# A change to a kernel

A Trainium2 kernel in Tile for eight cores. Each change is traced through the code before it is run; then its result is given, and at the end why.

## The inputs

From the reference program:

~~~python
kernel_name = 'mk_seq_postln_d1_jaxref_r8_39df27'
_drawn_inputs = setup_float32
def setup_float32(seed: int=0):
    np.random.seed(seed)
    _w = jnp.asarray
    def _L0_attn_setup():
        import jax, jax.numpy as jnp
        import numpy as np
        D_MODEL = 128
        NUM_HEADS = 16
        D_K = D_MODEL // NUM_HEADS
        ROPE_THETA = 10000.0
        def _apply_rope(t):
            S, dk = (t.shape[-2], t.shape[-1])
            inv_freq = 1.0 / ROPE_THETA ** (jnp.arange(0, dk, 2) / dk)
            angles = jnp.outer(jnp.arange(S), inv_freq)
            cos = jnp.repeat(jnp.cos(angles), 2, axis=-1).astype(t.dtype)
            sin = jnp.repeat(jnp.sin(angles), 2, axis=-1).astype(t.dtype)
            t_even = t[..., 0::2]
            t_odd = t[..., 1::2]
            t_rot = jnp.stack([-t_odd, t_even], axis=-1).reshape(t.shape)
            return t * cos + t_rot * sin
        key = jax.random.key(0)
        kx, kq, kk, kv, ko = jax.random.split(key, 5)
        B, S = (4, 256)
        std = (2.0 / (D_MODEL + D_MODEL)) ** 0.5
        def w(k):
            return jax.random.truncated_normal(k, -3.0, 3.0, (D_MODEL, D_MODEL), jnp.float32) * std
        return {'x': jax.random.normal(kx, (B, S, D_MODEL), jnp.float32), 'Wq': w(kq), 'Wk': w(kk), 'Wv': w(kv), 'Wo': w(ko)}
    _L0_attn_in = _L0_attn_setup()
    def _L0_ffn_setup():
        import jax, jax.numpy as jnp
        import numpy as np
        B, S, H, E, F = (2, 256, 128, 8, 512)
        key = jax.random.key(0)
        k1, k2, k3, k4 = jax.random.split(key, 4)
        h = jax.random.normal(k1, (B, S, H), dtype=jnp.float32)
        Wr = jax.random.normal(k2, (H, E), dtype=jnp.float32) / np.sqrt(H)
        W1 = jax.random.normal(k3, (E, H, F), dtype=jnp.float32) / np.sqrt(H)
        W2 = jax.random.normal(k4, (E, F, H), dtype=jnp.float32) / np.sqrt(F)
        return {'h': h, 'Wr': Wr, 'W1': W1, 'W2': W2}
    _L0_ffn_in = _L0_ffn_setup()
    _d = {'L0_attn_x': _L0_attn_in['x'], 'L0_attn_Wq': _L0_attn_in['Wq'], 'L0_attn_Wk': _L0_attn_in['Wk'], 'L0_attn_Wv': _L0_attn_in['Wv'], 'L0_attn_Wo': _L0_attn_in['Wo'], 'L0_ffn_Wr': _L0_ffn_in['Wr'], 'L0_ffn_W1': _L0_ffn_in['W1'], 'L0_ffn_W2': _L0_ffn_in['W2']}
    _x0 = _d['L0_attn_x']
    _d['L0_attn_x'] = jax.random.normal(jax.random.fold_in(jax.random.key(0), 1), (4, 1024, 128), dtype=_x0.dtype)
    del _x0
    return _d
def setup_float32(seed=0):
    import zlib
    import numpy as np
    out = dict(_drawn_inputs(seed))
    spreads = {}
    factors = {}
    for name, (base, spread) in spreads.items():
        noise = np.random.default_rng([zlib.crc32(name.encode()), seed]).standard_normal(out[name].shape)
        drawn = base * np.exp(spread * noise) if base else spread * noise
        out[name] = jnp.asarray(drawn.astype(out[name].dtype))
    for name, factor in factors.items():
        out[name] = (out[name] * factor).astype(out[name].dtype)
    return out
def setup_inputs():
    return {k: jnp.asarray(v).astype(jnp.bfloat16) for k, v in setup_float32(0).items()}
~~~

## The kernel

This version passes the check below. Lines that stand in the diff are not repeated here, as marked.

~~~python
import numpy as np
import ml_dtypes
# ... lines 3 to 50 stand in the diff
        tc.sbuf_pool(name="pp", bufs=4) as ppool,
        tc.psum_pool(name="psS", bufs=2) as psS,
        tc.psum_pool(name="psO", bufs=1) as psO,
        tc.psum_pool(name="psH", bufs=2) as psH,
        tc.psum_pool(name="psY", bufs=1) as psY,
# ... lines 56 to 306 stand in the diff
        ) as cc:
            for t in range(4):
                cc.remote_dma_broadcast_einops(
                    every[t][:], ot[t][:], remote_sem=cc.sems[t], repeat="R p f -> S p R f"
                )
# ... lines 312 to 317 stand in the diff
~~~

## The check

Each version is built for the chip and then run in the instruction-level simulator with its race detector on. The run must end, and the outputs must be finite and agree with the reference within bounds. A version can fail by a data race, a semaphore race, a deadlock, NaN or inf, wrong values, a read of memory that it has not written, or a refusal by the build. The simulator fills memory that was never written with NaN and refuses most reads of bytes that still belong to an earlier tile. Tile gives a tile its slot at its first write; tiles of one tag take their slots in the order in which the code first writes them, while other ready work may be reordered; a deadlock over slots is found when the kernel is built.

## Change 1, to the kernel above

~~~diff
--- before.py
+++ after.py
@@ -3,48 +3,50 @@
 from concourse import bass, mybir
 F32 = mybir.dt.float32
 BF = mybir.dt.bfloat16
-U32 = mybir.dt.uint32
+I32 = mybir.dt.int32
 A = mybir.AluOpType
 ACT = mybir.ActivationFunctionType
 X = mybir.AxisListType.X
+ET = mybir.EngineType
 S, D, H, DK, E, F = 1024, 128, 16, 8, 8, 512
 EPS = 1e-5
+SC = float(1.0 / np.sqrt(DK))
+BOUND = 60.0
+BOUND_BITS = int(np.float32(BOUND / SC).view(np.int32))
+NEG = -1e30
 def input_shard_spec():
     return {"L0_attn_x": (("core_a", "core_b"), None, None)}
 def _tables():
+    b = ml_dtypes.bfloat16
     inv = 1.0 / 10000.0 ** (np.arange(0, DK, 2) / DK)
     ang = np.outer(np.arange(S), inv)
-    cos = np.repeat(np.cos(ang), 2, axis=-1)
-    sin = np.repeat(np.sin(ang), 2, axis=-1)
-    cosT = np.tile(cos.T, (H, 1))
-    sinT = np.tile(sin.T, (H, 1))
-    tk = np.stack([cosT, sinT], axis=1)
+    cosT = np.tile(np.repeat(np.cos(ang), 2, axis=-1).T, (H, 1))
+    sinT = np.tile(np.repeat(np.sin(ang), 2, axis=-1).T, (H, 1))
+    rope = np.stack([np.stack([m.reshape(128, 4, 256)[:, t] for m in (cosT, sinT)], 1) for t in range(4)], 0)
     k = np.arange(128)[:, None]
     i = np.arange(64)[None, :]
-    own = np.zeros((2, 128, 2 * 512 + 64))
-    for c in range(2):
-        own[c, :, 0:512] = cosT[:, c::2]
-        own[c, :, 512:1024] = sinT[:, c::2]
-        own[c, :, 1024:1088] = np.where(2 * i + c >= k, 0.0, -1e5)
-    ident = np.eye(128)
-    hm = np.zeros((128, H, 128))
+    negm = np.stack([np.where(2 * i + c >= k, 0.0, NEG) for c in range(2)], 1)
+    q = np.arange(128)[:, None]
+    kk = np.arange(256)[None, :]
+    negq = np.stack([np.where(2 * q + c >= kk, 0.0, NEG) for c in range(2)], 1)
+    hm = np.zeros((128, H))
+    hm2 = np.zeros((128, H))
     for h in range(H):
-        hm[8 * h : 8 * h + 8, h, :] = 1.0
-    b = ml_dtypes.bfloat16
-    return tk.astype(b), own.astype(b), ident.astype(b), hm.astype(b)
+        hm[8 * h : 8 * h + 8, h] = 1.0
+        hm2[64 + h if h < 8 else h - 8, h] = 1.0
+    small = np.concatenate([np.eye(128), hm, negm.reshape(128, 128)], 1)
+    smallf = np.concatenate([np.eye(128), hm2], 1).astype(np.float32)
+    return rope.astype(b), small.astype(b), negq.astype(b), smallf
 def kernel(tc, ins, outs):
     nc = tc.nc
     x = ins["L0_attn_x"][0]
-    tk, own, ident, hm = _tables()
-    d_tk = nc.inline_tensor(tk, name="rope_k")
-    d_own = nc.inline_tensor(own, name="own_tabs")
-    d_id = nc.inline_tensor(ident, name="ident")
-    d_hm = nc.inline_tensor(hm, name="headmask")
-    d_idf = nc.inline_tensor(np.eye(128).astype(np.float32), name="identf")
-    pidp = nc.gpsimd.partition_id()
-    cpool = pidp % 2
-    pide = nc.tensor.partition_id()
-    cpe = pide % 2
+    rope, small, negq, smallf = _tables()
+    d_rope = nc.inline_tensor(rope, name="rope_tab")
+    d_small = nc.inline_tensor(small, name="small_tab")
+    d_negq = nc.inline_tensor(negq, name="negq_tab")
+    d_smallf = nc.inline_tensor(smallf, name="smallf_tab")
+    cpool = nc.gpsimd.partition_id() % 2
+    cpe = nc.tensor.partition_id() % 2
     with (
         tc.sbuf_pool(name="const", bufs=1) as cp,
         tc.sbuf_pool(name="work", bufs=2) as wp,
@@ -56,251 +58,418 @@
     ):
         x_sb = [cp.tile([128, 2, 128], BF, name=f"x_sb{t}") for t in range(4)]
         xv = x.rearrange("(t p c) d -> t p c d", t=4, c=2)
-        idb = cp.tile([128, 128], BF, name="idb")
+        smt = cp.tile([128, 272], BF, name="smt")
+        smf = cp.tile([128, 144], F32, name="smf")
         wq = cp.tile([128, 128], BF, name="wq")
         wk = cp.tile([128, 128], BF, name="wk")
         wv = cp.tile([128, 128], BF, name="wv")
         wo = cp.tile([128, 128], BF, name="wo")
         wr = cp.tile([128, E], BF, name="wr")
         wrf = cp.tile([128, E], F32, name="wrf")
-        idf = cp.tile([128, 128], F32, name="idf")
-        tkt = cp.tile([128, 2, 1024], BF, name="tkt")
-        ownt = cp.tile([128, 1088], BF, name="ownt")
-        hmt = cp.tile([128, H, 128], BF, name="hmt")
-        xo = cp.tile([128, 4, 128], BF, name="xo")
+        tab = [cp.tile([128, 2, 384], BF, name=f"tab{t}") for t in range(4)]
+        ngq = cp.tile([128, 2, 256], BF, name="ngq")
         w1 = cp.tile([128, E, 512], BF, name="w1")
         w2 = cp.tile([128, E, 4, 128], BF, name="w2")
+        idb = smt[:, 0:128]
+        hms = smt[:, 128:144]
+        idf = smf[:, 0:128]
+        hm2 = smf[:, 128:144]
         nc.sync.dma_start(out=x_sb[0][:], in_=xv[0])
         nc.scalar.dma_start(out=wk[:], in_=ins["L0_attn_Wk"][:, :])
-        nc.sync.dma_start(out=idb[:], in_=d_id[:, :])
+        nc.sync.dma_start(out=smt[:], in_=d_small[:, :])
         nc.scalar.dma_start(out=wq[:], in_=ins["L0_attn_Wq"][:, :])
-        nc.sync.dma_start(out=tkt[:], in_=d_tk[:, :, :])
-        nc.gpsimd.dma_start(
-            out=ownt[:], in_=d_own[bass.ds(cpool, 1), :, :].rearrange("o p f -> p (o f)")
-        )
+        nc.sync.dma_start(out=tab[0][:, :, 0:256], in_=d_rope[0])
         nc.sync.dma_start(out=x_sb[1][:], in_=xv[1])
+        nc.scalar.dma_start(out=wv[:], in_=ins["L0_attn_Wv"][:, :])
+        nc.sync.dma_start(out=tab[1][:, :, 0:256], in_=d_rope[1])
         nc.sync.dma_start(out=x_sb[2][:], in_=xv[2])
+        nc.sync.dma_start(out=tab[2][:, :, 0:256], in_=d_rope[2])
         nc.sync.dma_start(out=x_sb[3][:], in_=xv[3])
-        nc.scalar.dma_start(out=wv[:], in_=ins["L0_attn_Wv"][:, :])
-        nc.scalar.dma_start(out=hmt[:], in_=d_hm[:, :, :])
-        nc.gpsimd.dma_start(
-            out=xo[:],
-            in_=x.rearrange("(t p c) d -> p t c d", t=4, c=2)[:, :, bass.ds(cpool, 1), :].rearrange(
-                "p t o d -> p t (o d)"
-            ),
-        )
+        nc.sync.dma_start(out=tab[3][:, :, 0:256], in_=d_rope[3])
+        nc.sync.dma_start(out=ngq[:], in_=d_negq[:, :, :])
+        nc.sync.dma_start(out=smf[:], in_=d_smallf[:, :])
         nc.sync.dma_start(out=wo[:], in_=ins["L0_attn_Wo"][:, :])
         nc.sync.dma_start(out=wr[:], in_=ins["L0_ffn_Wr"][:, :])
-        nc.sync.dma_start(out=idf[:], in_=d_idf[:, :])
         nc.sync.dma_start(out=w1[:], in_=ins["L0_ffn_W1"].rearrange("e h f -> h e f"))
-        nc.sync.dma_start(out=w2[:], in_=ins["L0_ffn_W2"].rearrange("e (a p) h -> p e a h", p=128))
+        nc.sync.dma_start(out=w2[:], in_=ins["L0_ffn_W2"].rearrange("e (p a) h -> p e a h", a=4))
         kA = cp.tile([128, 1024], BF, name="kA")
         kB = cp.tile([128, 1024], BF, name="kB")
-        nc.gpsimd.memset(kA[64:128, :], 1.0)
-        nc.gpsimd.memset(kB[0:64, :], 1.0)
         vaug = cp.tile([128, 8, H, 9], BF, name="vaug")
-        nc.gpsimd.memset(vaug[:, :, :, 8:9], 1.0)
         pz = [cp.tile([128, H, 128], BF, name=f"pz{i}") for i in range(2)]
-        for i in range(2):
-            nc.gpsimd.memset(pz[i][:, :, 0:64], 0.0)
         wqr = cp.tile([128, 128], BF, name="wqr")
         wkr = cp.tile([128, 128], BF, name="wkr")
-        eps_t = cp.tile([128, 1], F32, name="eps_t")
         nhalf = cp.tile([128, 1], F32, name="nhalf")
-        nc.vector.memset(nhalf[:], -0.5)
-        for w, wrot in ((wk, wkr), (wq, wqr)):
-            a = w[:].rearrange("p (i two) -> p i two", two=2)
-            b = wrot[:].rearrange("p (i two) -> p i two", two=2)
-            nc.scalar.activation(b[:, :, 0:1], a[:, :, 1:2], ACT.Copy, scale=-1.0)
-            nc.scalar.activation(b[:, :, 1:2], a[:, :, 0:1], ACT.Copy)
-        nc.vector.tensor_copy(wrf[:], wr[:])
-        idbp = idb
+        e1 = cp.tile([128, 1], F32, name="e1")
+        negm = cp.tile([128, 64], BF, name="negm")
+        hmt = cp.tile([128, H, 128], BF, name="hmt")
+        dum = cp.tile([128, 512], BF, name="dum")
         xT = [cp.tile([128, 256], BF, name=f"xT{t}") for t in range(4)]
         qm = [cp.tile([128, H, 128], BF, name=f"qm{t}") for t in range(4)]
-        def setup(t):
+        am = [cp.tile([128, 3], F32, name=f"am{t}") for t in range(4)]
+        mk = [cp.tile([128, 1], F32, name=f"mk{t}") for t in range(4)]
+        flag = [cp.tile([1, 1], F32, name=f"flag{t}") for t in range(4)]
+        ot = [cp.tile([128, 128], BF, name=f"ot{t}") for t in range(4)]
+        every = [cp.tile([128, 8, 128], BF, name=f"every{t}") for t in range(4)]
+        def kq_step(t):
             pst = psH.tile([128, 2, 128], BF, name="pst", tag="h")
             for c in range(2):
-                nc.tensor.transpose(pst[:, c, :], x_sb[t][:, c, :], idbp[:])
-            nc.scalar.activation(xT[t][:].rearrange("d (n c) -> d c n", c=2), pst[:], ACT.Copy)
-            xn = xT[t][:]
-            psk = psS.tile([128, 1024], F32, name="psk", tag="s")
-            nc.tensor.matmul(psk[:, 0:256], wk[:], xn, start=True, stop=True)
-            nc.tensor.matmul(psk[:, 512:768], wkr[:], xn, start=True, stop=True)
-            t1 = wp.tile([128, 256], BF, name="t1")
-            t2 = wp.tile([128, 256], BF, name="t2")
+                nc.tensor.transpose(pst[:, c, :], x_sb[t][:, c, :], idb)
+            ev = nc.scalar.activation if t == 0 else None
+            if t == 0:
+                nc.scalar.activation(xT[t][:].rearrange("d (n c) -> d c n", c=2), pst[:], ACT.Copy)
+            else:
+                nc.vector.tensor_copy(xT[t][:].rearrange("d (n c) -> d c n", c=2), pst[:])
+        kqt = [None] * 4
+        def proj_step(t):
+            xq = xT[t][:, bass.ds(cpe, 128, step=2)]
+            p1 = psH.tile([128, 512], F32, name="p1", tag="h")
+            nc.tensor.matmul(p1[:, 0:256], wk[:], xT[t][:], start=True, stop=True)
+            nc.tensor.matmul(p1[:, 256:384], wq[:], xq, start=True, stop=True)
+            p2 = psH.tile([128, 512], F32, name="p2", tag="h")
+            nc.tensor.matmul(p2[:, 0:256], wkr[:], xT[t][:], start=True, stop=True)
+            nc.tensor.matmul(p2[:, 256:384], wqr[:], xq, start=True, stop=True)
+            t1 = wp.tile([128, 384], BF, name="t1")
+            t2 = wp.tile([128, 384], BF, name="t2")
+            nc.vector.tensor_tensor(t1[:], p1[:, 0:384], tab[t][:, 0, :], A.mult)
+            nc.vector.tensor_tensor(t2[:], p2[:, 0:384], tab[t][:, 1, :], A.mult)
+            kq = wp.tile([128, 384], BF, name="kq")
+            nc.vector.tensor_tensor(kq[:], t1[:], t2[:], A.add)
+            kqt[t] = kq
+        def amax_step(t):
+            kq = kqt[t]
+            nc.vector.tensor_reduce(
+                am[t][:], kq[:].rearrange("p (a n) -> p a n", a=3), X, A.max, apply_absolute_value=True
+            )
+            bq = wp.tile([128, 1], BF, name="bq")
+            if t == 0:
+                nc.vector.tensor_tensor(mk[t][:], am[t][:, 0:1], am[t][:, 1:2], A.max)
+            else:
+                nc.vector.scalar_tensor_tensor(
+                    mk[t][:], am[t][:, 0:1], am[t][:, 1:2], mk[t - 1][:], A.max, A.max
+                )
+            nc.vector.tensor_tensor(bq[:], mk[t][:], am[t][:, 2:3], A.mult)
+            pf = psY.tile([128, H], F32, name="pf", tag="y")
+            nc.tensor.matmul(pf[:], bq[:].broadcast_to([128, 128]), hms, start=True, stop=True)
+            return pf
+        def flag_step(t, pf):
+            nc.vector.tensor_reduce(flag[t][:], pf[0:1, :], X, A.max)
+        def copy_step(t):
+            kq = kqt[t]
             sl = slice(256 * t, 256 * t + 256)
-            nc.vector.tensor_tensor(t1[:], psk[:, 0:256], tkt[:, 0, sl], A.mult)
-            nc.vector.tensor_tensor(t2[:], psk[:, 512:768], tkt[:, 1, sl], A.mult)
-            nc.vector.tensor_tensor(kA[0:64, sl], t1[0:64, :], t2[0:64, :], A.add)
-            nc.vector.tensor_tensor(kB[64:128, sl], t1[64:128, :], t2[64:128, :], A.add)
-            psq = psS.tile([128, 1024], F32, name="psq", tag="s")
-            xq = xT[t][:, bass.ds(cpe, 128, step=2)]
-            nc.tensor.matmul(psq[:, 0:128], wq[:], xq, start=True, stop=True)
-            nc.tensor.matmul(psq[:, 512:640], wqr[:], xq, start=True, stop=True)
-            q1 = wp.tile([128, 128], BF, name="q1")
-            q2 = wp.tile([128, 128], BF, name="q2")
-            q3 = wp.tile([128, 128], BF, name="q3")
-            nc.vector.tensor_tensor(q1[:], psq[:, 0:128], ownt[:, 128 * t : 128 * t + 128], A.mult)
-            nc.vector.tensor_tensor(
-                q2[:], psq[:, 512:640], ownt[:, 512 + 128 * t : 640 + 128 * t], A.mult
+            if t == 0:
+                nc.scalar.activation(kA[0:64, sl], kq[0:64, 0:256], ACT.Copy)
+                nc.scalar.activation(kB[64:128, sl], kq[64:128, 0:256], ACT.Copy)
+            else:
+                nc.gpsimd.tensor_copy(kA[0:64, sl], kq[0:64, 0:256])
+                nc.gpsimd.tensor_copy(kB[64:128, sl], kq[64:128, 0:256])
+        def mask_step(t, half):
+            hs = slice(8 * half, 8 * half + 8)
+            eng = nc.vector if t <= 1 else nc.gpsimd
+            eng.tensor_tensor(
+                qm[t][:, hs, :], hmt[:, hs, :],
+                kqt[t][:, 256:384].unsqueeze(1).broadcast_to([128, 8, 128]), A.mult,
             )
-            nc.vector.tensor_tensor(q3[:], q1[:], q2[:], A.add)
-            eng = nc.vector if t == 0 else nc.gpsimd
-            eng.tensor_tensor(
-                qm[t][:], hmt[:], q3[:].unsqueeze(1).broadcast_to([128, H, 128]), A.mult
-            )
+        def v_step(t):
             psv = psH.tile([128, 2, H, 8], F32, name="psv", tag="h")
             for j in range(2):
                 nc.tensor.matmul(
                     psv[:, j, :, :].rearrange("p h d -> p (h d)"),
-                    xT[t][:, 128 * j : 128 * j + 128],
-                    wv[:],
-                    start=True,
-                    stop=True,
-                )
-            nc.vector.tensor_copy(vaug[:, 2 * t : 2 * t + 2, :, 0:8], psv[:])
-        negm = ownt[:, 1024:1088]
-        SC = float(1.0 / np.sqrt(DK))
-        def attn(t):
-            po = psO.tile([128, H, 9], F32, name="po", tag="o")
-            first = True
+                    xT[t][:, 128 * j : 128 * j + 128], wv[:], start=True, stop=True,
+                )
+            if t == 0:
+                nc.scalar.activation(vaug[:, 0:2, :, 0:8], psv[:], ACT.Copy)
+            else:
+                nc.vector.tensor_copy(vaug[:, 2 * t : 2 * t + 2, :, 0:8], psv[:])
+        def guard(t):
+            r = nc.values_load(
+                flag[t][0:1, 0:1].bitcast(I32), engines=[ET.PE, ET.DVE],
+                skip_runtime_bounds_check_because="any bit pattern is a valid outcome",
+            )
+            n = 256 * (t + 1)
+            with tc.If(r > BOUND_BITS, preferred_fallthrough_block=False):
+                mc = wp.tile([128, 128], F32, name="mc")
+                nc.vector.memset(mc[:], 0.0)
+                for h in range(H):
+                    kt = kA if h < 8 else kB
+                    ps = psS.tile([128, 1024], F32, name="ps", tag="s")
+                    for b0 in range(0, n, 512):
+                        nn = min(512, n - b0)
+                        last = b0 + nn == n
+                        nc.tensor.matmul(
+                            ps[:, b0 : b0 + nn], qm[t][:, h, :], kt[:, b0 : b0 + nn],
+                            start=True, stop=not last,
+                        )
+                        if last:
+                            nc.tensor.matmul(
+                                ps[:, n - 256 : n], idb, ngq[:, bass.ds(cpe, 1), :], start=False, stop=True
+                            )
+                    col = 64 + h if h < 8 else h - 8
+                    nc.vector.tensor_reduce(mc[:, col : col + 1], ps[:, 0:n], X, A.max)
+                mcb = wp.tile([128, 128], BF, name="mcb")
+                nc.vector.tensor_scalar(mcb[:], mc[:], -1.0, None, A.mult)
+                pm = psH.tile([128, 128], BF, name="pm", tag="h")
+                nc.tensor.transpose(pm[:], mcb[:], idb)
+                for h in range(H):
+                    nc.vector.scalar_tensor_tensor(
+                        qm[t][:, h, :], pm[:], hm2[:, h : h + 1], qm[t][:, h, :], A.mult, A.add
+                    )
+        chunks = []
+        for t in range(4):
             for kb in range(2 * t + 1):
                 for half in range(2):
-                    kt = kA if half == 0 else kB
-                    ps = psS.tile([128, 1024], F32, name="ps", tag="s")
-                    for g in range(2):
-                        h0 = 8 * half + 4 * g
-                        diag = kb == 2 * t
-                        o = ps[:, 512 * g : 512 * g + 512]
+                    chunks.append((t, kb, half))
+            chunks.append((t, 2 * t + 1, 2))
+        po = [None] * 4
+        pstile = {}
+        ptile = {}
+        def scores(ci):
+            t, kb, half = chunks[ci]
+            ps = psS.tile([128, 1024], F32, name="ps", tag="s")
+            ksl = slice(128 * kb, 128 * kb + 128)
+            if half < 2:
+                kt = kA if half == 0 else kB
+                diag = kb == 2 * t
+                for g in range(2):
+                    h0 = 8 * half + 4 * g
+                    o = ps[:, 512 * g : 512 * g + 512]
+                    nc.tensor.matmul(o, kt[:, ksl], qm[t][:, h0 : h0 + 4, :], start=True, stop=not diag)
+                    if diag:
                         nc.tensor.matmul(
-                            o, kt[:, 128 * kb : 128 * kb + 128], qm[t][:, h0 : h0 + 4, :],
-                            start=True, stop=not diag,
+                            o.rearrange("p (h n) -> p h n", h=4)[:, :, 0:64], idb,
+                            negm[:].unsqueeze(1).broadcast_to([128, 4, 64]), start=False, stop=True,
                         )
-                        if diag:
-                            nc.tensor.matmul(
-                                o.rearrange("p (h n) -> p h n", h=4)[:, :, 0:64],
-                                idb[:],
-                                negm.unsqueeze(1).broadcast_to([128, 4, 64]),
-                                start=False, stop=True,
-                            )
-                    p = ppool.tile([128, 8, 128], BF, name="p")
-                    nc.scalar.activation(p[:].rearrange("p h n -> p (h n)"), ps[:], ACT.Exp, scale=SC)
-                    for j in range(8):
-                        h = 8 * half + j
-                        nc.tensor.matmul(
-                            po[:, h, :], p[:, j, :], vaug[:, kb, h, :],
-                            start=first, stop=False, skip_group_check=True,
-                        )
-                        first = False
-            kb = 2 * t + 1
-            ps = psS.tile([128, 1024], F32, name="ps", tag="s")
-            for half in range(2):
-                kt = kA if half == 0 else kB
-                o = ps[:, 512 * half : 512 * half + 512]
+            else:
+                for g in range(2):
+                    kt = kA if g == 0 else kB
+                    o = ps[:, 512 * g : 512 * g + 512]
+                    nc.tensor.matmul(
+                        o, kt[:, ksl], qm[t][:, 8 * g : 8 * g + 8, 64:128], start=True, stop=False
+                    )
+                    nc.tensor.matmul(
+                        o.rearrange("p (h n) -> p h n", h=8), idb,
+                        negm[:].unsqueeze(1).broadcast_to([128, 8, 64]), start=False, stop=True,
+                    )
+            pstile[ci] = ps
+        def expo(ci):
+            t, kb, half = chunks[ci]
+            ps = pstile.pop(ci)
+            if half < 2:
+                p = ppool.tile([128, 8, 128], BF, name="p")
+                nc.scalar.activation(p[:].rearrange("p h n -> p (h n)"), ps[:], ACT.Exp, scale=SC)
+            else:
+                p = pz[t % 2]
+                nc.scalar.activation(
+                    p[:, :, 64:128], ps[:].rearrange("p (h n) -> p h n", h=16), ACT.Exp, scale=SC
+                )
+            ptile[ci] = p
+        def pv(ci):
+            t, kb, half = chunks[ci]
+            if kb == 0 and half == 0:
+                po[t] = psO.tile([128, H, 9], F32, name="po", tag="o")
+            p = ptile.pop(ci)
+            hh = range(8 * half, 8 * half + 8) if half < 2 else range(H)
+            for j, h in enumerate(hh):
                 nc.tensor.matmul(
-                    o, kt[:, 128 * kb : 128 * kb + 128], qm[t][:, 8 * half : 8 * half + 8, 64:128],
-                    start=True, stop=False,
-                )
-                nc.tensor.matmul(
-                    o.rearrange("p (h n) -> p h n", h=8), idb[:],
-                    negm.unsqueeze(1).broadcast_to([128, 8, 64]), start=False, stop=True,
-                )
-            p = pz[t % 2]
-            nc.scalar.activation(
-                p[:, :, 64:128], ps[:].rearrange("p (h n) -> p h n", h=16), ACT.Exp, scale=SC
-            )
-            for h in range(H):
-                nc.tensor.matmul(
-                    po[:, h, :], p[:, h, :], vaug[:, kb, h, :],
-                    start=False, stop=True, skip_group_check=True,
-                )
-            return po
-        def layernorm(src, dst_list, nm):
+                    po[t][:, h, :], p[:, j, :], vaug[:, kb, h, :],
+                    start=(kb == 0 and h == 0), stop=(half == 2), skip_group_check=True,
+                )
+        def ln_stats(src):
             st = wp.tile([128, 6], F32, name="st")
             nc.vector.bn_stats(st[:], src)
             mv = wp.tile([128, 2], F32, name="mv")
             nc.vector.bn_aggr(mv[:], st[:])
             ve = wp.tile([128, 1], F32, name="ve")
-            nc.gpsimd.tensor_scalar(ve[:], mv[:, 1:2], EPS, 1.0, A.add, A.mult)
+            nc.vector.tensor_scalar(ve[:], mv[:, 1:2], EPS, None, A.add)
             rs = wp.tile([128, 1], F32, name="rs")
             nc.gpsimd.tensor_tensor(rs[:], ve[:], nhalf[:], A.pow)
-            for dst in dst_list:
-                nc.vector.tensor_scalar(dst, src, mv[:, 0:1], rs[:], A.subtract, A.mult)
-        ot = [cp.tile([128, 128], BF, name=f"ot{t}") for t in range(4)]
-        def post(t, po):
-            rc = wp.tile([128, H, 1], F32, name="rc")
-            nc.vector.reciprocal(rc[:], po[:, :, 8:9])
-            on = wp.tile([128, H, 8], BF, name="on")
-            nc.vector.tensor_tensor(on[:], po[:, :, 0:8], rc[:].broadcast_to([128, H, 8]), A.mult)
-            pt = psY.tile([128, 128], BF, name="pt", tag="y")
-            nc.tensor.transpose(pt[:], on[:].rearrange("p h d -> p (h d)"), idb[:])
-            onT = wp.tile([128, 128], BF, name="onT")
-            nc.vector.tensor_copy(onT[:], pt[:])
-            py = psY.tile([128, 128], F32, name="py", tag="y")
-            nc.tensor.matmul(py[:], onT[:], wo[:], start=True, stop=False)
-            nc.tensor.matmul(py[:], idb[:], xo[:, t, :], start=False, stop=True)
-            h1 = wp.tile([128, 128], F32, name="h1")
-            layernorm(py[:], [h1[:]], "a")
-            ph = psY.tile([128, 128], F32, name="ph", tag="y")
-            nc.tensor.transpose(ph[:], h1[:], idf[:])
-            h1Tf = wp.tile([128, 128], F32, name="h1Tf")
-            h1T = wp.tile([128, 128], BF, name="h1T")
-            nc.vector.tensor_copy(h1T[:], ph[:])
-            nc.vector.tensor_copy(h1Tf[:], ph[:])
-            pl = psY.tile([128, E], F32, name="pl", tag="y")
-            nc.tensor.matmul(pl[:], h1Tf[:], wrf[:], start=True, stop=True)
-            lg = wp.tile([128, E], F32, name="lg")
-            nc.vector.tensor_copy(lg[:], pl[:])
-            m8 = wp.tile([128, 8], F32, name="m8")
-            nc.vector.max(m8[:], lg[:])
-            G = wp.tile([128, E], F32, name="G")
-            nm = wp.tile([128, 1], F32, name="nm")
-            nc.vector.tensor_scalar(nm[:], m8[:, 0:1], -1.0, None, A.mult)
-            ex = wp.tile([128, E], F32, name="ex")
-            nc.scalar.activation(ex[:], lg[:], ACT.Exp, bias=nm[:])
-            sel = wp.tile([128, E], F32, name="sel")
-            nc.vector.scalar_tensor_tensor(sel[:], lg[:], m8[:, 1:2], ex[:], A.is_ge, A.mult)
-            ss = wp.tile([128, 1], F32, name="ss")
-            nc.vector.tensor_reduce(ss[:], sel[:], X, A.add)
-            rss = wp.tile([128, 1], F32, name="rss")
-            nc.vector.reciprocal(rss[:], ss[:])
-            nc.vector.tensor_scalar(G[:], sel[:], rss[:], None, A.mult)
-            acc = h1
-            for e0 in range(0, E, 4):
-                hids = []
-                for e in range(e0, e0 + 4):
+            return mv, rs
+        def post_steps(t):
+            st = {}
+            def s1():
+                rc = wp.tile([128, H, 1], F32, name="rc")
+                nc.vector.reciprocal(rc[:], po[t][:, :, 8:9])
+                on = wp.tile([128, H, 8], BF, name="on")
+                nc.vector.tensor_tensor(on[:], po[t][:, :, 0:8], rc[:].broadcast_to([128, H, 8]), A.mult)
+                st["on"] = on
+            def s2():
+                pt = psH.tile([128, 128], BF, name="pt", tag="h")
+                nc.tensor.transpose(pt[:], st["on"][:].rearrange("p h d -> p (h d)"), idb)
+                onT = wp.tile([128, 128], BF, name="onT")
+                nc.vector.tensor_copy(onT[:], pt[:])
+                st["onT"] = onT
+            def s3():
+                py = psH.tile([128, 128], F32, name="py", tag="h")
+                nc.tensor.matmul(py[:], st["onT"][:], wo[:], start=True, stop=False)
+                nc.tensor.matmul(py[:], idb, x_sb[t][:, bass.ds(cpe, 1), :], start=False, stop=True)
+                st["mv"], st["rs"] = ln_stats(py[:])
+                st["py"] = py
+            def s4():
+                h1 = wp.tile([128, 128], F32, name="h1")
+                nc.vector.tensor_scalar(h1[:], st["py"][:], st["mv"][:, 0:1], st["rs"][:], A.subtract, A.mult)
+                st["h1"] = h1
+            def s5():
+                ph = psH.tile([128, 128], F32, name="ph", tag="h")
+                nc.tensor.transpose(ph[:], st["h1"][:], idf)
+                h1T = wp.tile([128, 128], BF, name="h1T")
+                nc.vector.tensor_copy(h1T[:], ph[:])
+                h1Tf = wp.tile([128, 128], F32, name="h1Tf")
+                nc.vector.tensor_copy(h1Tf[:], ph[:])
+                st["h1T"], st["h1Tf"] = h1T, h1Tf
+            def s6():
+                pl = psH.tile([128, E], F32, name="pl", tag="h")
+                nc.tensor.matmul(pl[:], st["h1Tf"][:], wrf[:], start=True, stop=True)
+                lg = wp.tile([128, E], F32, name="lg")
+                nc.vector.tensor_copy(lg[:], pl[:])
+                m8 = wp.tile([128, 8], F32, name="m8")
+                nc.vector.max(m8[:], lg[:])
+                d = wp.tile([128, 1], F32, name="d")
+                nc.vector.tensor_tensor(d[:], m8[:, 1:2], m8[:, 0:1], A.subtract)
+                ex = wp.tile([128, 1], F32, name="ex")
+                nc.gpsimd.tensor_tensor(ex[:], e1[:], d[:], A.pow)
+                st.update(lg=lg, m8=m8, ex=ex)
+            def s7():
+                ex, m8, lg = st["ex"], st["m8"], st["lg"]
+                den = wp.tile([128, 1], F32, name="den")
+                nc.vector.tensor_scalar(den[:], ex[:], 1.0, None, A.add)
+                w1_ = wp.tile([128, 1], F32, name="w1_")
+                nc.vector.reciprocal(w1_[:], den[:])
+                w2_ = wp.tile([128, 1], F32, name="w2_")
+                nc.vector.tensor_tensor(w2_[:], ex[:], w1_[:], A.mult)
+                dw = wp.tile([128, 1], F32, name="dw")
+                nc.vector.tensor_tensor(dw[:], w1_[:], w2_[:], A.subtract)
+                ga = wp.tile([128, E], F32, name="ga")
+                nc.vector.tensor_scalar(ga[:], lg[:], m8[:, 1:2], w2_[:], A.is_ge, A.mult)
+                gb = wp.tile([128, E], F32, name="gb")
+                nc.vector.tensor_scalar(gb[:], lg[:], m8[:, 0:1], dw[:], A.is_ge, A.mult)
+                G = wp.tile([128, E], F32, name="G")
+                nc.vector.tensor_tensor(G[:], ga[:], gb[:], A.add)
+                st["G"] = G
+                st["acc"] = st["h1"]
+            hid = {}
+            def f1(e):
+                def go():
                     phd = psH.tile([128, 4, 128], F32, name="phd", tag="h")
+                    w1v = w1[:, e, :].rearrange("h (p a) -> h a p", a=4)
                     for f in range(4):
-                        nc.tensor.matmul(
-                            phd[:, f, :], w1[:, e, 128 * f : 128 * f + 128], h1T[:], start=True, stop=True
+                        nc.tensor.matmul(phd[:, f, :], w1v[:, f, :], st["h1T"][:], start=True, stop=True)
+                    hd = wp.tile([128, 4, 128], BF, name="hd", bufs=4)
+                    if t == 3 and e % 2 == 1:
+                        nc.scalar.activation(hd[:], phd[:], ACT.Relu)
+                    else:
+                        nc.vector.tensor_scalar(hd[:], phd[:], 0.0, None, A.max)
+                    hid[e] = hd
+                return go
+            def f2(e):
+                def go():
+                    if e % 4 == 0:
+                        st["pe"] = psY.tile([128, 4, 128], F32, name="pe", tag="y")
+                    pe = st["pe"]
+                    hd = hid.pop(e)
+                    for f in range(4):
+                        nc.tensor.matmul(pe[:, e % 4, :], hd[:, f, :], w2[:, e, f, :], start=f == 0, stop=f == 3)
+                return go
+            def f3(e4):
+                def go():
+                    for j in range(4):
+                        e = 4 * e4 + j
+                        na = wp.tile([128, 128], F32, name="na")
+                        nc.vector.scalar_tensor_tensor(
+                            na[:], st["pe"][:, j, :], st["G"][:, e : e + 1], st["acc"][:], A.mult, A.add
                         )
-                    hid = wp.tile([128, 4, 128], BF, name=f"hid{e % 4}")
-                    nc.vector.tensor_scalar(hid[:], phd[:], 0.0, None, A.max)
-                    hids.append(hid)
-                pe = psY.tile([128, 4, 128], F32, name="pe", tag="y")
-                for j in range(4):
-                    for f in range(4):
-                        nc.tensor.matmul(
-                            pe[:, j, :], hids[j][:, f, :], w2[:, e0 + j, f, :], start=f == 0, stop=f == 3
-                        )
-                for j in range(4):
-                    na = wp.tile([128, 128], F32, name="na")
-                    nc.vector.scalar_tensor_tensor(
-                        na[:], pe[:, j, :], G[:, e0 + j : e0 + j + 1], acc[:], A.mult, A.add
+                        st["acc"] = na
+                return go
+            def s8():
+                st["mv"], st["rs"] = ln_stats(st["acc"][:])
+            def s9():
+                nc.vector.tensor_scalar(ot[t][:], st["acc"][:], st["mv"][:, 0:1], st["rs"][:], A.subtract, A.mult)
+            pe_ffn = [f1(0), f1(1), f2(0), f1(2), f2(1), f1(3), f2(2), f1(4), f2(3), f3(0), f1(5), f1(6),
+                      f2(4), f2(5), f1(7), f2(6), f2(7), f3(1), s8, s9]
+            return [s1], [s2, s3, s4, s5, s6, s7] + pe_ffn
+        with tc.manual_schedule(engines={ET.PE, ET.Activation, ET.DVE, ET.Pool}):
+            nc.vector.memset(dum[:], 0.0)
+            nc.gpsimd.memset(kA[64:128, :], 1.0)
+            nc.gpsimd.memset(kB[0:64, :], 1.0)
+            pw = psS.tile([128, 1024], F32, name="pw", tag="s")
+            for _ in range(5):
+                nc.tensor.matmul(pw[:, 0:512], dum[:, 0:128], dum[:], start=True, stop=True)
+            for w, wrot in ((wk, wkr), (wq, wqr)):
+                a = w[:].rearrange("p (i two) -> p i two", two=2)
+                b = wrot[:].rearrange("p (i two) -> p i two", two=2)
+                nc.vector.tensor_scalar(b[:, :, 0:1], a[:, :, 1:2], -1.0, None, A.mult)
+                nc.vector.tensor_copy(b[:, :, 1:2], a[:, :, 0:1])
+            nc.vector.memset(nhalf[:], -0.5)
+            nc.vector.memset(e1[:], float(np.e))
+            kq_step(0)
+            nc.scalar.activation(
+                hmt[:], hms.unsqueeze(2).broadcast_to([128, H, 128]), ACT.Copy
+            )
+            for t in range(4):
+                nc.gpsimd.tensor_copy(
+                    tab[t][:, :, 256:384], tab[t][:, :, bass.ds(cpool, 128, step=2)]
+                )
+                if t == 0:
+                    nc.gpsimd.tensor_copy(
+                        negm[:],
+                        smt[:, 144:272].rearrange("p (c n) -> p c n", c=2)[:, bass.ds(cpool, 1), :].rearrange(
+                            "p o n -> p (o n)"
+                        ),
                     )
-                    acc = na
-            layernorm(acc[:], [ot[t][:]], "b")
-        setup(0)
-        pos = [None] * 4
-        pos[0] = attn(0)
-        setup(1)
-        setup(2)
-        setup(3)
-        post(0, pos[0])
-        for t in range(1, 4):
-            pos[t] = attn(t)
-            post(t, pos[t])
-        every = [cp.tile([128, 8, 128], BF, name=f"every{t}") for t in range(4)]
+                    nc.gpsimd.memset(vaug[:, :, :, 8:9], 1.0)
+                    for i in range(2):
+                        nc.gpsimd.memset(pz[i][:, :, 0:64], 0.0)
+            proj_step(0)
+            pf = amax_step(0)
+            copy_step(0)
+            v_step(0)
+            mask_step(0, 0)
+            flag_step(0, pf)
+            mask_step(0, 1)
+            nc.vector.tensor_copy(wrf[:], wr[:])
+            guard(0)
+            pend = {}
+            def setup_fill(t):
+                def am_go():
+                    pend[t] = amax_step(t)
+                return [
+                    lambda: kq_step(t), lambda: proj_step(t), lambda: (copy_step(t), am_go()),
+                    lambda: (mask_step(t, 0), v_step(t)), lambda: (flag_step(t, pend[t]), mask_step(t, 1)),
+                ]
+            fillers = []
+            NCH = len(chunks)
+            first_of = {t: min(i for i, c in enumerate(chunks) if c[0] == t) for t in range(4)}
+            last_of = {t: max(i for i, c in enumerate(chunks) if c[0] == t) for t in range(4)}
+            fillers += setup_fill(1)
+            scores(0)
+            for i in range(NCH):
+                if i + 1 < NCH:
+                    tn = chunks[i + 1][0]
+                    if i + 1 == first_of[tn]:
+                        while fillers and tn == 1:
+                            fillers.pop(0)()
+                        guard(tn)
+                    scores(i + 1)
+                expo(i)
+                if i >= 1:
+                    pv(i - 1)
+                    tp = chunks[i - 1][0]
+                    if i - 1 == last_of[tp]:
+                        a, b = post_steps(tp)
+                        a[0]()
+                        if tp == 0:
+                            fillers = b[:6] + setup_fill(2) + b[6:]
+                        elif tp == 1:
+                            fillers = fillers + setup_fill(3) + b
+                        else:
+                            fillers = fillers + b
+                nf = 2
+                for _ in range(nf):
+                    if fillers:
+                        fillers.pop(0)()
+            pv(NCH - 1)
+            a, b = post_steps(3)
+            a[0]()
+            for f in fillers + b:
+                f()
         ov = outs[0].rearrange("b (t p c) d -> t p b (c d)", t=4, c=2)
         with tc.collective(
             replica_groups=[list(range(8))], shared_outs=[e[:] for e in every], sems=4
@@ -312,6 +481,4 @@
             for t in range(4):
                 cc.wait_inc(cc.sems[t], 16, acquire=[every[t][:]])
         for t in range(4):
-            nc.sync.dma_start(
-                out=ov[t], in_=every[t][:].rearrange("p (b c) d -> p b (c d)", c=2)
-            )
+            nc.sync.dma_start(out=ov[t], in_=every[t][:].rearrange("p (b c) d -> p b (c d)", c=2))
~~~

### Trace

1. Hunks in order.
   - Tables are regrouped into `rope`, `small`, `negq`, `smallf`, and `SC`, `BOUND_BITS`, `NEG` are new.
   - Constant loads go to `smt`, `smf`, `tab[t]`, `ngq`. `w2` uses the split `(p a)`, and `w1v` matches it.
   - `setup` is cut into `kq_step`, `proj_step`, `amax_step`, `flag_step`, `copy_step`, `mask_step`, `v_step`.
   - `guard(t)` loads `flag[t]` into PE and DVE registers and may correct `qm[t]`.
   - `attn` becomes `scores`, `expo`, `pv` over a `chunks` list (tags "s", "p", "o").
   - `post` becomes a list of closures (tags "h", "y").
   - Everything is issued inside `tc.manual_schedule(engines={ET.PE, ET.Activation, ET.DVE, ET.Pool})`, with `fillers` popped two per chunk.
   - The collective tail changes only in formatting.

2. PSUM space. `psS` has 2 slots of 4096 bytes, which is 4 banks. `psO` has 1, `psH` 2 and `psY` 1. The total is 8 banks, the number that the Trainium skill's page "PSUM — Partial Sum Buffer" gives per partition. `p1` and `p2` are [128, 512] F32, exactly one bank each. The space fits.

3. Tables and loads. `rope[t]` is [128, 2, 256] and lands in `tab[t][:, :, 0:256]`. Pool fills columns 256:384 with step 2 from `cpool`, whose largest index is 1 + 254 = 255. `small` has 128 + 16 + 128 = 272 columns, as `smt` does. `smallf` has 144, as `smf` does. `negm` comes from columns 144:272 viewed as (2, 64). All agree.

4. Are Pool operands kept out of PSUM? The `pow` calls read `ve`, `nhalf`, `e1`, `d` in SBUF. `copy_step` and `mask_step` read `kq` and `hmt` in SBUF. None touches PSUM.

5. Does tag "y", with one slot, lock up? `pf` is written in `amax_step` and read in `flag_step`, two fillers later. In the filler list only `mask_step`/`v_step` stands between them, which uses tag "h". `pe` is taken at `f2(0)` and read last at `f3(0)`, then taken at `f2(4)` and read last at `f3(1)`. The lists keep the setup fillers outside those spans. No cycle appears.

6. Accumulation. `pe[:, e % 4, :]` uses `start=f == 0` for four groups in one bank, but each group ends before the next starts, so cleared bits do no harm. `pv` starts only at `kb == 0 and h == 0`. `po[1]` is first written by `pv(3)` at i=4, after `a[0]()` read `po[0]` at i=3. That order is sound.

7. `hd` has `bufs=4`. The most live at once is three (`f1(5)`, `f1(6)` while 4 is still held). Four slots suffice.

8. The chunk list by hand. t=0: one kb times two halves plus one is 3 chunks, 0..2. t=1: 6 + 1 = 7 chunks, 3..9. t=2: 10 + 1 = 11 chunks, 10..20. t=3: 14 + 1 = 15 chunks, 21..35. So `first_of` is 0, 3, 10, 21 and `last_of[0]` = 2, `last_of[1]` = 9.

9. Is `setup_fill(1)` finished before `guard(1)`? It has 5 closures. i=0 pops `kq_step`, `proj_step`. i=1 pops the copy/amax and the mask/v closures. At i=2, i+1 = 3, and `while fillers and tn == 1:` drains the last one before `guard(1)`. This one is closed by the drain.

10. Is `setup_fill(2)` finished before `guard(2)`? At i=3 `pv(2)` makes `fillers = b[:6] + setup_fill(2) + b[6:]`, of length 6 + 5 + 20 = 31. `pe_ffn` counts 20: ten through `f3(0)`, then `f1(5)`, `f1(6)`, `f2(4)`, `f2(5)`, `f1(7)`, `f2(6)`, `f2(7)`, `f3(1)`, `s8`, `s9`. Pops at i=3, 4, 5 take s2..s7. Pops at i=6, 7 take four of the setup closures. i=8 takes `flag_step(2, ...)` with `mask_step(2, 1)`, then `f1(0)`. `guard(2)` comes at i=9, since i+1 = 10. Setup is done one trip earlier, although the drain does not apply to tn = 2.

11. Is `setup_fill(3)` finished before `guard(3)`? At i=9 the pops are `f1(1)` and `f2(0)`, so 17 of `b[6:]` remain. At i=10 `pv(9)` gives `fillers = fillers + setup_fill(3) + b`, and the setup closures sit at positions 18..22. Two pops per trip at i=10..19 make 20. They take the 17 FFN closures, then `kq_step(3)`, `proj_step(3)` and `copy_step(3)` with `amax_step(3)`.

12. At i=20, i+1 = 21 = `first_of[3]` and tn = 3, so the `while` does not drain. `guard(3)` is issued at the head of the trip, before that trip's pops. Cross-check from i=3: 17 trips of two pops are 34, while 6 + 5 + 20 + 5 = 36 are needed. Two closures are missing: `(mask_step(3, 0), v_step(3))` and `(flag_step(3, pend[3]), mask_step(3, 1))`.

13. What does `guard(3)` then read? It runs `nc.values_load(flag[t][0:1, 0:1].bitcast(I32), ...)`. The only writer of `flag[3]` is `nc.vector.tensor_reduce(flag[t][:], pf[0:1, :], X, A.max)` in `flag_step`, which is traced later, at i=20's pops. No memset of `flag` exists. As the read precedes the write in program order, the tracked dependency can only make the write follow the read. On DVE and PE the manual schedule keeps the written order as well.

14. `scores(21)` follows at once and reads `qm[3][:, 0:4, :]` and the heads up to 7. Its only unconditional writer is `mask_step(3, 0)`, also issued later, so those bytes too are unwritten at that read. `kA` for kb=0 is written already. Could another path write `qm[3]` first? Only the guard's branch, and it reads `qm[3]` itself.

15. Weighing. The fault does not depend on timing: the filler queue is two closures short at the third head, on every core. The first thing met is the load of `flag[3]`, whose bytes nobody has written, followed by matmuls over unwritten `qm[3]`. NaN spreading, or a build stop because the tile has no slot at that read, are lesser possibilities, since the first write comes only later. The forecast is a read of never-written memory.

Verdict before the run: it reads memory that it has not written, or goes out of bounds (chance of passing: 4 in 100).

### Result

The version read memory that it had not written, or went out of bounds.

~~~text
concourse.bass_interp.WorkerFailure: Worker process crashed during simulation: 1 (exit code 1), 2 (exit code 1), 3 (exit code 1), 4 (exit code 1), 5 (exit code 1), 6 (exit code 1), 7 (exit code 1), 8 (exit code 1)
Worker 1 raised RuntimeError: Attempt to read data for sbuf tensor flag3_187 (id: 56) accessed memory that's uninitialized
(The other workers' errors are in this exception's `raised`, and on stderr.)
~~~

## Trying a fix

Steps 12 and 13 found this fault: the message's `flag3_187` is `flag[3]`, read by `guard(3)` at i=20 on workers 1 to 8 while the last two `setup_fill(3)` closures were still queued. A repair must issue those two before the guard, leaving `b` queued.

~~~diff
--- before.py
+++ after.py
@@ -445,5 +445,5 @@
                     tn = chunks[i + 1][0]
                     if i + 1 == first_of[tn]:
-                        while fillers and tn == 1:
+                        while fillers and (tn == 1 or (tn == 3 and len(fillers) > len(b))):
                             fillers.pop(0)()
                         guard(tn)
~~~

At the third head 28 closures remain and `b` holds 26, so the loop issues exactly the mask/v and flag/mask closures, writing `flag[3]` and `qm[3]` before their readers. For tn = 1 the test stops before `b`. Tag "y" keeps its order, with `pf` released before the next `pe`; tag "h" needs no third slot. The remaining risk is a later fault, such as the values from `guard(3)` or the tail, that the crash hid. Chance of passing: 86 in 100.

The patched version passed the check.

The patched version passed, which bears out that the read of `flag[3]` failed because its writer, the second of those two closures, was still queued behind the first; it was not run on a chip. The patch cures the fault. `v_step(3)`, in the same closure as `mask_step(3, 0)`, now comes before `scores(21)`, earlier than its first reader needs. `guard(2)` still rests on the count of pops alone; the same kind of drain could cover it.

## Why change 1 failed

Tile makes a read wait only for writers that stand before it in program order; a writer issued later follows the read. Before the change, `setup(3)` stood whole ahead of `attn(3)`.

A run on the chip would go wrong too, by the code: the branch would follow leftover bytes, and `scores(21)` multiplies heads 0 to 7 of `qm[3]` before their mask product exists (not run).

The trace in hindsight. The forecast was right. Steps 11 to 13 decided it, and their counts hold.

Two statements in step 1 are false. One is "Everything is issued inside `tc.manual_schedule`": the input DMAs stand before that block and the collective and output DMAs after it. The other calls `SC` new: the old kernel already had `SC = float(1.0 / np.sqrt(DK))`, and the change only moves it to the top of the file. Nothing rests on either.

The result settles step 15's doubt: neither a build stop nor NaN came first. Step 14's read of `qm[3]` was not reported. It has the same cause, and the patched version lacks it.

To carry over. When setup work is turned into closures popped at a fixed rate, count pops against queue length up to each consumer, and check whether any forced drain covers every consumer or only one. If closures are moved ahead, recheck the pool slots held by those they overtake.
